# A change to a kernel

A Trainium2 kernel in raw Bass. Each change is traced through the code before it is run; then its result is given, and at the end why.

## The inputs

The reference program's inputs, by name, type and shape:

~~~text
x: float32 [8, 256, 128]
ctx_1024: float32 [8, 512, 128]
mask_1x1xSxS2_ff0: float32 [1, 1, 256, 512]
L0_xattn_Wq: float32 [128, 128]
L0_xattn_Wk: float32 [128, 128]
L0_xattn_Wv: float32 [128, 128]
L0_xattn_Wo: float32 [128, 128]
L0_ffn_gate_w: float32 [16, 128]
L0_ffn_bias_e: float32 [16]
L0_ffn_up_w: float32 [16, 64, 128]
L0_ffn_down_w: float32 [16, 128, 64]
L0_ffn_shared_up: float32 [256, 128]
L0_ffn_shared_down: float32 [128, 256]
L1_xattn_W: float32 [128, 256]
L1_xattn_b: float32 [128]
L1_ffn_w_router: float32 [128, 8]
L1_ffn_w_up: float32 [7, 128, 512]
L1_ffn_w_gate: float32 [7, 128, 512]
L1_ffn_w_down: float32 [7, 512, 128]
L1_ffn_ws_up: float32 [128, 512]
L1_ffn_ws_gate: float32 [128, 512]
L1_ffn_ws_down: float32 [512, 128]
L2_xattn_Wq: float32 [128, 128]
L2_xattn_bq: float32 [128]
L2_xattn_Aq: float32 [16, 128]
L2_xattn_Bq: float32 [128, 16]
L2_xattn_Wf: float32 [256, 128]
L2_xattn_bf: float32 [256]
L2_xattn_Af: float32 [16, 128]
L2_xattn_Bf: float32 [256, 16]
L2_xattn_Wp: float32 [128, 128]
L2_xattn_bp: float32 [128]
L2_xattn_Ap: float32 [16, 128]
L2_xattn_Bp: float32 [128, 16]
L2_ffn_gate: float32 [128, 8]
L2_ffn_experts_w1: float32 [8, 128, 512]
L2_ffn_experts_w2: float32 [8, 512, 128]
L2_ffn_experts_w3: float32 [8, 128, 512]
L3_xattn_Wq: float32 [128, 128]
L3_xattn_bq: float32 [128]
L3_xattn_Wk: float32 [128, 128]
L3_xattn_bk: float32 [128]
L3_xattn_Wv: float32 [128, 128]
L3_xattn_bv: float32 [128]
L3_xattn_Wo: float32 [128, 128]
L3_xattn_bo: float32 [128]
L3_ffn_expert_sel: float32 [64, 128]
L3_ffn_keys: float32 [64, 128, 128]
L3_ffn_values: float32 [64, 128, 128]
~~~

## The kernel

This version passes the check below. Parts that the changes do not touch are left out, as marked.

~~~python
from contextlib import ExitStack
import numpy as np
import concourse.bass as bass
from concourse import mybir
F32 = mybir.dt.float32
BF16 = mybir.dt.bfloat16
F16 = mybir.dt.float16
I32 = mybir.dt.int32
U32 = mybir.dt.uint32
ACT = mybir.ActivationFunctionType
ALU = mybir.AluOpType
AX = mybir.AxisListType
ds = bass.ds
P = 128
B = 8
TOK = 256
N = B * TOK
NT = N // P
TPB = TOK // P
# ... lines 20 to 29 left out
EPS = 1e-5
E_GATED = 8
HID = 512
# ... lines 33 to 44 left out
class Count:
    def __init__(self, eng, sem, base=0):
        self.eng, self.sem, self.base, self.n = eng, sem, base, 0
    def add(self, ins):
        ins.then_inc(self.sem, 1)
        self.n += 1
    def wait(self):
        self.eng.wait_ge(self.sem, self.base + self.n)
    def link(self, ins):
        self.add(ins)
        self.wait()
class Core:
    def __init__(self, nc, ctx):
# ... lines 58 to 61 left out
        self.xn = self.sb("xn", [P, NT, P], F32)
        self.xnT = self.sb("xnT", [P, N], F32)
        self.wa = self.sb("wa", [P, 64 * 256], F32)
        self.wb = self.sb("wb", [P, 8 * 1536], F32)
        self.ident = self.sb("ident", [P, P], F32)
        self.ident_bf = self.sb("ident_bf", [P, P], BF16)
        self.ones = self.sb("ones", [P, P], F32)
        self.stats = self.sb("stats", [P, NT + TPB, 6], F32)
        self.mean_var = self.sb("mean_var", [P, NT, 2], F32)
        self.std = self.sb("std", [P, NT], F32)
        self.rstd = self.sb("rstd", [P, NT], F32)
# ... lines 73 to 77 left out
        self.norm = {n: self.sem("norm_" + n) for n in ("stats", "var", "std", "by_dve", "by_act", "turned", "kept")}
        self.scattered, self.back_in = self.sem("scattered"), [self.sem(f"back_in{k}") for k in range(8)]
        self.rows_in = nc.dram_tensor("rows_in", [TABLE, P], F32)
        self.rows3, self.rows3_zero = nc.dram_tensor("rows3", [TABLE3, P], F32), [self.sem(f"rows3_zero{k}") for k in range(3)]
        self.zeros_set = self.sem("zeros_set")
# ... lines 83 to 88 stand in the diff
        at = slice(tile, tile + 1) if isinstance(tile, int) else ds(tile, 1)
        return self.nc.vector.bn_stats(self.stats[:, at, :].rearrange("p o s -> p (o s)"), self.x[:, at, :].rearrange("p o d -> p (o d)"))
    def sb(self, name, shape, dt):
        return self.ctx.enter_context(self.nc.sbuf_tensor(name, shape, dt))
    def sem(self, name):
        return self.ctx.enter_context(self.nc.semaphore(name))
# ... lines 95 to 99 left out
    def sb(self, name, shape, dt):
        return self.buffers.enter_context(self.c.nc.sbuf_tensor(self.tag + name, shape, dt))
    def sem(self, name):
        s = self.signals.enter_context(self.c.nc.semaphore(self.tag + name))
        self.sems.append(s)
        return s
# ... lines 106 to 108 left out
def zero_used(c, sp):
    numbers = sorted(s.num for phase in c.used for s in phase.sems)
    while numbers:
        first = last = numbers.pop(0)
        while numbers and numbers[0] == last + 1:
            last = numbers.pop(0)
        sp.sem_clear(range(first, last + 1))
def release_used(c):
    for phase in c.used:
        phase.signals.close()
    c.used = []
def need(eng, sem, n):
    if not isinstance(n, int) or n > 0:
        eng.wait_ge(sem, n)
def norm_phase(c, n):
    nc = c.nc
    stat, var, std, turned, kept = c.norm["stats"], c.norm["var"], c.norm["std"], c.norm["turned"], c.norm["kept"]
# ... lines 126 to 129 left out
    with nc.Block() as block:
# ... lines 131 to 134 left out
        def _(dve):
            for t in range(NT):
                nc.vector.bn_aggr(c.mean_var[:, t, :], c.stats[:, TPB + t, :]).then_inc(stat, 1)
            dve.wait_ge(stat, NT * (n + 1))
            nc.vector.tensor_scalar(c.rstd[:, :], c.mean_var[:, :, 1], EPS, None, ALU.add).then_inc(var, 1)
            dve.wait_ge(std, n + 1)
            nc.vector.reciprocal(c.rstd[:, :], c.std[:, :]).then_inc(var, 1)
            dve.wait_ge(var, 3 * n + 2)
            nc.vector.scalar_tensor_tensor(out=c.shift[:, :], in0=c.mean_var[:, :, 0], scalar=-1.0, in1=c.rstd[:, :],
                                           op0=ALU.mult, op1=ALU.mult).then_inc(var, 1)
            for t in tiles_of("by_dve"):
                nc.vector.tensor_scalar(c.xn[:, t, :], c.x[:, TPB + t, :], c.mean_var[:, t, 0:1],
                                        c.rstd[:, t:t + 1], ALU.subtract, ALU.mult).then_inc(c.norm["by_dve"], 1)
        @block.scalar
        def _(act):
            act.wait_ge(var, 3 * n + 1)
            nc.scalar.activation(c.std[:, :], c.rstd[:, :], ACT.Sqrt).then_inc(std, 1)
            act.wait_ge(var, 3 * n + 3)
            for t in tiles_of("by_act"):
                nc.scalar.activation(c.xn[:, t, :], c.x[:, TPB + t, :], ACT.Identity, bias=c.shift[:, t:t + 1],
                                     scale=c.rstd[:, t:t + 1]).then_inc(c.norm["by_act"], 1)
            for q in range(QUADS):
                act.wait_ge(turned, QUADS * n + q + 1)
                nc.scalar.copy(c.xnT[:, 512 * q:512 * q + 512], c.bank[q][:, :]).then_inc(kept, 1)
# ... lines 159 to 180 left out
def attention_phase(c, layer, arg):
# ... lines 182 to 189 left out
    with Phase(c, tag) as ph:
        sb, sem = ph.sb, ph.sem
# ... lines 192 to 236 left out
        taken, stat, var, std, scaled = sem("taken"), sem("stat"), sem("var"), sem("std"), sem("scaled")
        turned_n, kept_n = sem("turned_n"), sem("kept_n")
        const, moved, x_in = sem("const"), sem("moved"), [sem("x_in0"), sem("x_in1")]
        split_step, bias_row_out, bias_kept, bias_added = sem("split_step"), sem("bias_row_out"), sem("bias_kept"), sem("bias_added")
        bias_scaled = sem("bias_scaled")
        loaded, mask_in = sem("loaded"), sem("mask_in")
# ... lines 243 to 247 left out
        proj_k, proj_q, proj_v = sem("proj_k"), sem("proj_q"), sem("proj_v")
        full_k, full_q, full_v = sem("full_k"), sem("full_q"), sem("full_v")
# ... lines 250 to 279 left out
        with nc.Block() as block:
            @block.sync
            def _(sp):
                def load_ctx(b):
                    sp.dma_start(ctxT[:, b % 2, :], arg["ctxT"][:, b, 0:keys]).then_inc(ctx_in[b % 2], 16)
                def k_out(b):
                    reach(sp, parts_k, b + 1)
                    for first, n, part in ((0, 3, 0), (3, 2, 1), (5, 1, 2)):
                        sp.dma_start(k_dram[b % 2, first:first + n].rearrange("s r k -> r s k"),
                                     k_part[:, part:part + 1, :].to_broadcast([P, n, keys])).then_inc(out_k, 16)
# ... lines 290 to 317 left out
                if causal:
                    load_ctx(0)
                    sp.dma_start(w[:, :, :], arg["a2_w"]).then_inc(loaded, 16)
                    sp.dma_start(lora_a[:, :, :], arg["a2_lora_a"]).then_inc(loaded, 16)
                    sp.dma_start(lora_b[:, :, :], arg["a2_lora_b"]).then_inc(loaded, 16)
                    sp.dma_start(bias_qk[:, :], arg["a2_bias_qk"]).then_inc(loaded, 16)
                    sp.dma_start(bias_row[:, :, :], arg["a2_bias_row"]).then_inc(loaded, 16)
                    sp.dma_start(bias_v[:, :], arg["a2_bias_v"]).then_inc(loaded, 16)
                    load_ctx(1)
                else:
                    xs = arg["x"].rearrange("b (t p) d -> p (b t) d", p=P)
                    sp.dma_start(c.x[:, TPB:TPB + 4, :], xs[:, 0:4, :]).then_inc(x_in[0], 16)
                    sp.dma_start(w[:, :, :], arg["a0_w"]).then_inc(loaded, 16)
                    load_ctx(0)
                    sp.dma_start(c.x[:, TPB + 4:, :], xs[:, 4:, :]).then_inc(x_in[1], 16)
# ... lines 333 to 366 left out
            def _(pool):
# ... lines 368 to 372 left out
                def split(chain, full, parts, done, ready):
# ... lines 374 to 376 left out
                    def second():
                        chain.wait()
                        chain.add(nc.gpsimd.tensor_tensor(parts[1], full, one(full), ALU.mult))
                    def third():
                        chain.wait()
                        nc.gpsimd.tensor_tensor(parts[2], full, parts[1], ALU.subtract).then_inc(done, 1)
# ... lines 383 to 389 left out
                def split_max(chain, b, g):
# ... lines 391 to 398 left out
                    nc.gpsimd.tensor_tensor(parts[2], rest, parts[1], ALU.subtract).then_inc(parts_m, 1)
                if not causal:
                    nc.gpsimd.memset(c.ident[:, :], 0.0).then_inc(const, 1)
# ... lines 402 to 442 left out
                if causal:
                    pool.wait_ge(bias_kept, 1)
                    xs = c.x[:, TPB:, :]
# ... lines 446 to 467 left out
            def _(dve):
# ... lines 469 to 476 left out
                def normalise_x(tiles, n):
# ... lines 478 to 481 left out
                    rstd = c.rstd[:, first:last]
# ... lines 483 to 560 left out
                def add_to_x(b):
# ... lines 562 to 564 left out
                    xs = c.x[:, TPB * (b + 1):TPB * (b + 2), :]
# ... lines 566 to 689 left out
            def _(pe):
# ... lines 691 to 859 left out
                def turn_x(q):
                    pe.wait_ge(scaled, 4 * q + 4)
                    for t in range(4 * q, 4 * q + 4):
                        last = nc.tensor.transpose(x_bank[q][:, P * (t % 4):P * (t % 4) + P], c.xn[:, t, :], c.ident[:, :])
                    last.then_inc(turned_n, 1)
# ... lines 865 to 902 left out
TPC = CHUNK // P
# ... lines 904 to 914 left out
def dense_block(c, ph, up, gate, down, weighted, router, hidden, first=0, chunks=NC):
    nc = c.nc
    tiles = len(up)
# ... lines 918 to 934 left out
    with nc.Block() as block:
# ... lines 936 to 994 left out
        def _(dve):
            def add_to_x(q):
                dve.wait_ge(down_done, q + 1)
                xs = c.x[:, TPB + TPC * (first + q):TPB + TPC * (first + q + 1), :]
# ... lines 999 to 1038 left out
class Router0:
# ... lines 1040 to 1042 left out
        sb = ph.sb
# ... lines 1044 to 1054 left out
        self.at = sb("at", [P, NT, 8], U32)
# ... lines 1056 to 1061 left out
        self.loaded, self.logits, self.scored = ph.sem("r_loaded"), ph.sem("r_logits"), ph.sem("r_scored")
        self.step, self.ready = ph.sem("r_step"), ph.sem("r_ready")
        self.turned, self.kept, self.copied = ph.sem("r_turned"), ph.sem("r_kept"), ph.sem("r_copied")
# ... lines 1065 to 1107 left out
    def dve(self, dve):
# ... lines 1109 to 1129 left out
        before = c.const[:, BEFORE_AT:BEFORE_AT + 16].rearrange("p (g h) -> p g h", g=4).unsqueeze(1).to_broadcast([P, NT, 4, 4])
# ... lines 1131 to 1140 left out
        step.wait()
        for t in range(NT):
            step.add(v.max_index(self.at[:, t, :], self.top[:, t, :], self.masked[:, t, :]))
        step.wait()
# ... lines 1145 to 1153 left out
        step.link(v.scalar_tensor_tensor(out=weight, in0=weight, scalar=ROUTED_SCALE, in1=self.den[:, :].unsqueeze(2).to_broadcast([P, NT, E0]),
                                         op0=ALU.mult, op1=ALU.mult))
# ... lines 1156 to 1159 left out
        v.tensor_tensor(part[2], weight, part[1], ALU.subtract).then_inc(self.ready, 1)
# ... lines 1161 to 1166 left out
def layer1_attention(c, arg):
    nc = c.nc
    with Phase(c, "a1_") as ph:
# ... lines 1170 to 1172 left out
        mean_ready, rows_out, rows_ready = (ph.sem(n) for n in ("mean", "rows_out", "rows_ready"))
        out_done, added = ph.sem("out_done"), ph.sem("added")
        with nc.Block() as block:
# ... lines 1176 to 1182 left out
            def _(pe):
# ... lines 1184 to 1186 left out
                nc.tensor.matmul(c.bank[7][0:B, 0:P], c.ones[0:1, 0:B], bias[:, :], start=False, stop=True).then_inc(rows_out, 1)
# ... lines 1188 to 1193 left out
            def _(act):
                nc.scalar.mul(mean[:, :], c.ctx_sum[:, :], 1.0 / CTX).then_inc(mean_ready, 1)
                act.wait_ge(rows_out, 1)
                nc.scalar.copy(rows[:, :], c.bank[7][0:B, 0:P]).then_inc(rows_ready, 1)
            @block.vector
            def _(dve):
                for q in range(NT // 4):
                    dve.wait_ge(out_done, 4 * (q + 1))
                    xs = c.x[:, TPB + 4 * q:TPB + 4 * q + 4, :]
                    nc.vector.tensor_tensor(xs, xs, c.bank[q][:, :].rearrange("p (t d) -> p t d", t=4), ALU.add).then_inc(added, 1)
# ... lines 1204 to 1214 left out
def layer1_shared(c, tag, first, chunks, pool, dve_last):
    with Phase(c, tag) as ph:
        at = (E_GATED - 1) * GATED_COLS
        gate, up, down = ([c.wa[:, at + skip + P * i:at + skip + P * i + P] for i in range(4)] for skip in (0, HID, 2 * HID))
        dense_block(c, ph, up, gate, down, 0, Beside(c, pool, dve_last), c.wa[:, L0_AT:], first, chunks)
class Routes3:
    def __init__(self, c, ph, arg):
        self.c, self.arg, self.E, self.K, self.last = c, arg, E3, 4, E3 - 1
        sb, sem = ph.sb, ph.sem
        E, K = self.E, self.K
# ... lines 1225 to 1228 left out
        self.at = sb("at", [P, NT, 8], U32)
        self.gate = sb("gate", [P, NT, K], F32)
# ... lines 1231 to 1235 left out
        self.before = sb("before", [P, NT + 1, E], BF16)
# ... lines 1237 to 1242 left out
        self.pos = sb("pos", [P, NT * K], I32)
# ... lines 1244 to 1257 left out
        self.loaded, self.step, self.const_bf = sem("r_loaded"), sem("r_step"), sem("r_const_bf")
        self.var, self.std, self.scaled = sem("r_var"), sem("r_std"), sem("r_scaled")
        self.turned, self.kept, self.logits, self.exped = sem("r_turned"), sem("r_kept"), sem("r_logits"), sem("r_exped")
# ... lines 1261 to 1264 left out
    def tiles(self, b):
        return slice(TPB * b, TPB * b + TPB)
    def load(self, sp):
        sp.dma_start(self.w[:, :], self.arg["e3_router"]).then_inc(self.loaded, 16)
# ... lines 1269 to 1272 left out
    def dve_constants(self, dve):
        nc, c = self.c.nc, self.c
        nc.vector.tensor_copy(self.tri[:, :], c.const[:, TRI_AT:TRI_AT + P]).then_inc(self.const_bf, 1)
        nc.vector.memset(self.ones_bf[:, :], 1.0).then_inc(self.const_bf, 1)
        self.chain = Count(dve, self.step)
        self.chain.add(nc.vector.tensor_copy(self.iota_bf[:, :], c.const[:, IOTA_AT:IOTA_AT + self.E]))
        self.chain.add(nc.vector.tensor_scalar(self.region[:, :], c.const[:, IOTA_AT:IOTA_AT + self.E], float(REGION), None, ALU.mult))
        self.chain.link(nc.vector.memset(self.before[:, 0:1, :], 0.0))
    def dve_variance(self, dve, b):
        nc, c, chain, at = self.c.nc, self.c, self.chain, self.tiles(b)
        for t in range(TPB * b, TPB * b + TPB):
            chain.add(c.take_stats(TPB + t))
        chain.wait()
        for t in range(TPB * b, TPB * b + TPB):
            chain.add(nc.vector.bn_aggr(c.mean_var[:, t, :], c.stats[:, TPB + t, :]))
        chain.wait()
        nc.vector.tensor_scalar(c.rstd[:, at], c.mean_var[:, at, 1], EPS, None, ALU.add).then_inc(self.var, 1)
    def act_std(self, act, b):
        c, at = self.c, self.tiles(b)
        act.wait_ge(self.var, b + 1)
        c.nc.scalar.activation(c.std[:, at], c.rstd[:, at], ACT.Sqrt).then_inc(self.std, 1)
    def dve_scale(self, dve, b):
        nc, c, chain, at = self.c.nc, self.c, self.chain, self.tiles(b)
        dve.wait_ge(self.std, b + 1)
        chain.link(nc.vector.reciprocal(c.rstd[:, at], c.std[:, at]))
        for t in range(TPB * b, TPB * b + TPB):
            nc.vector.tensor_scalar(c.xn[:, t, :], c.x[:, TPB + t, :], c.mean_var[:, t, 0:1],
                                    c.rstd[:, t:t + 1], ALU.subtract, ALU.mult).then_inc(self.scaled, 1)
# ... lines 1301 to 1306 left out
    def act_keep(self, act, b):
        act.wait_ge(self.turned, b + 1)
        need(act, self.logits, b - 1)
        self.c.nc.scalar.copy(self.xT[:, b % 2, :], self.turn_bank[:, 0:TOK]).then_inc(self.kept, 1)
    def pe_logits(self, pe, b):
        nc = self.c.nc
        pe.wait_ge(self.loaded, 16)
        pe.wait_ge(self.kept, b + 1)
# ... lines 1315 to 1323 left out
    def dve_pick(self, dve, b):
        v, chain, at, E, K = self.c.nc.vector, self.chain, self.tiles(b), self.E, self.K
# ... lines 1326 to 1330 left out
        chain.wait()
        for t in range(TPB * b, TPB * b + TPB):
            chain.add(v.max_index(self.at[:, t, :], self.top[:, t, :], self.key[:, t, :]))
        chain.wait()
# ... lines 1335 to 1358 left out
    def dve_place(self, dve, b):
        v, chain, K = self.c.nc.vector, self.chain, self.K
        dve.wait_ge(self.ranked, b + 1)
        ranks = self.rank_bank[:, 0:TPB * self.E].rearrange("p (t e) -> p t e", t=TPB)
        v.tensor_tensor(self.place[:, :, :], ranks, self.region[:, :].unsqueeze(1).to_broadcast([P, TPB, self.E]), ALU.add).then_inc(self.placed, 1)
# ... lines 1364 to 1366 left out
        at = slice(TPB * K * b, TPB * K * (b + 1))
        chain.link(v.tensor_reduce(self.pos_f[:, at].rearrange("p (t k) -> p t k", t=TPB), self.spread[:, :, :, :], AX.X, ALU.add))
        v.tensor_copy(self.pos[:, at], self.pos_f[:, at]).then_inc(self.pos_done, 1)
    def pool_scatter(self, pool, b):
        c, K = self.c, self.K
        if b == 0:
            wait_for_zeros(c, pool)
        pool.wait_ge(self.pos_done, b + 1)
        for t in range(TPB * b, TPB * b + TPB):
            for j in range(K):
                pool.indirect_dma_start(out=c.rows3[:, :], out_offset=bass.IndirectOffsetOnAxis(ap=self.pos[:, K * t + j:K * t + j + 1], axis=0),
                                        in_=c.xn[:, t, :], in_offset=None).then_inc(c.scattered, 16)
# ... lines 1379 to 1381 left out
    def dve_table(self, dve):
# ... lines 1383 to 1401 left out
        v.scalar_tensor_tensor(out=table[:, 3:4], in0=table[:, 0:1], scalar=float(REGION // P), in1=table[:, 2:3],
                               op0=ALU.mult, op1=ALU.add).then_inc(self.table_done, 1)
# ... lines 1404 to 1409 left out
        chain.add(v.scalar_tensor_tensor(out=self.first_mix[:, :], in0=pairs[:, :, 1], scalar=float(TILE_FIELD), in1=pairs[:, :, 0],
                                         op0=ALU.mult, op1=ALU.add))
# ... lines 1412 to 1417 left out
        chain.link(v.scalar_tensor_tensor(out=self.delta[:, :], in0=self.delta[:, :], scalar=float(P), in1=self.region[:, :],
                                          op0=ALU.mult, op1=ALU.subtract))
    def dve_packed(self, dve, g):
        v, chain, K, E = self.c.nc.vector, Count(dve, self.packing), self.K, self.E
        chain.n = 4 * g
        n = NT * K // 4
        at = slice(n * g, n * g + n)
        spread = self.spread_all[:, at, :]
        chain.link(v.tensor_tensor(spread, self.hot[:, :, :, :].rearrange("p t k e -> p (t k) e")[:, at, :],
                                   self.delta[:, :].unsqueeze(1).to_broadcast([P, n, E]), ALU.mult))
# ... lines 1428 to 1430 left out
def layer3_attention(c, arg, routes):
    nc = c.nc
    KT = CTX // P
    with Phase(c, "a3_") as ph:
        sb, sem = ph.sb, ph.sem
# ... lines 1436 to 1438 left out
        bias_vo = sb("bias_vo", [P, 2, P], F32)
        ctxT = sb("ctxT", [P, 2, CTX], F32)
        qT = sb("qT", [P, 2, TOK], F32)
# ... lines 1442 to 1445 left out
        inverse = sb("inverse", [P, 2, TPB], F32)
# ... lines 1447 to 1452 stand in the diff
        full_q, full_k, full_v = sem("full_q"), sem("full_k"), sem("full_v")
        logits, max_done, exp_done = sem("logits"), sem("max_done"), sem("exp_done")
        turned, kept = sem("turned"), sem("kept")
        head_out, head_kept, out_done = sem("head_out"), sem("head_kept"), sem("out_done")
        inv_done, x_done, bias_added = sem("inv_done"), sem("x_done"), sem("bias_added")
        k_bank, q_bank, v_bank, l_bank, p_bank, o_bank = c.bank[0], c.bank[1], c.bank[2], c.bank[3:5], c.bank[5:7], c.bank[7]
        scale = float(P) ** -0.5
        with nc.Block() as block:
            @block.sync
            def _(sp):
# ... lines 1463 to 1468 stand in the diff
                    sp.dma_start(ctxT[:, b % 2, :], arg["ctxT"][:, b, :]).then_inc(ctx_in[b % 2], 16)
# ... lines 1470 to 1473 left out
            def _(pe):
                def project(b):
                    p = b % 2
                    pe.wait_ge(ctx_in[p], 16 * (b // 2) + 16)
# ... lines 1478 to 1491 stand in the diff
                    for t in range(TPB):
                        need(pe, exp_done, 2 * b + t - 1)
                        nc.tensor.matmul(l_bank[t][:, :], qT[:, b % 2, P * t:P * t + P], kT[:, b % 2, :], start=True, stop=True).then_inc(logits, 1)
                def turn(b):
                    for t in range(TPB):
                        pe.wait_ge(exp_done, 2 * b + t + 1)
                        need(pe, kept, 2 * b + t - 1)
                        for k in range(KT):
                            last = nc.tensor.transpose(p_bank[t][:, P * k:P * k + P], prob[:, b % 2, t, P * k:P * k + P], c.ident[:, :])
                        last.then_inc(turned, 1)
                def weigh(b):
                    pe.wait_ge(kept, 2 * b + 2)
                    pe.wait_ge(full_v, b + 1)
                    need(pe, x_done, b)
                    for k in range(KT):
                        last = nc.tensor.matmul(o_bank[:, 0:TOK], v[:, b % 2, k, :], probT[:, k, :], start=(k == 0), stop=(k == KT - 1))
                    last.then_inc(head_out, 1)
                def project_out(b):
                    pe.wait_ge(head_kept, b + 1)
                    for t in range(TPB):
                        last = nc.tensor.matmul(o_bank[:, TOK + P * t:TOK + P * t + P], headT[:, P * t:P * t + P], w[:, 3, :],
# ... lines 1513 to 1523 stand in the diff
                        pe.wait_ge(full_q, min(b + 2, B))
# ... lines 1525 to 1540 left out
            def _(act):
                def project(b):
                    act.wait_ge(proj_k, b + 1)
                    need(act, logits, 2 * b - 2)
# ... lines 1545 to 1550 stand in the diff
                        need(act, turned, 2 * b - 3 + t)
                        need(act, inv_done, b - 1)
                        nc.scalar.activation(prob[:, b % 2, t, :], l_bank[t][:, :], ACT.Exp, bias=neg_max[:, b % 2, t:t + 1],
                                             accum_out=total[:, b % 2, t:t + 1]).then_inc(exp_done, 1)
# ... lines 1555 to 1566 stand in the diff
                    nc.scalar.copy(headT[:, :], o_bank[:, 0:TOK]).then_inc(head_kept, 1)
                    if b >= 1:
                        routes.act_keep(act, b - 1)
                    if b < B - 1:
# ... lines 1571 to 1576 stand in the diff
            @block.vector
            def _(dve):
                def keep_v(b):
                    dve.wait_ge(proj_v, b + 1)
                    need(dve, head_out, b - 1)
                    nc.vector.tensor_tensor(v[:, b % 2, :, :], v_bank[:, :].rearrange("p (t d) -> p t d", t=KT),
                                            bias_vo[:, 0:1, :].to_broadcast([P, KT, P]), ALU.add).then_inc(full_v, 1)
                def maxima(b):
# ... lines 1585 to 1594 stand in the diff
                                                              in1=xs, op0=ALU.mult, op1=ALU.add)
# ... lines 1596 to 1604 stand in the diff
                        need(dve, head_out, b)
                        nc.vector.tensor_copy(probT[:, :, P * t:P * t + P], p_bank[t][:, :].rearrange("p (k q) -> p k q", k=KT)).then_inc(kept, 1)
# ... lines 1607 to 1612 stand in the diff
                        routes.dve_pick(dve, b - 2)
                    if b < B - 1:
# ... lines 1615 to 1622 stand in the diff
                routes.dve_pick(dve, B - 1)
                routes.dve_place(dve, B - 1)
                routes.dve_table(dve)
                for g in range(4):
# ... lines 1627 to 1637 stand in the diff
        layer3_attention(c, arg, routes)
        experts_phase(c, 3, arg, routes)
class Experts:
    def __init__(self, layer):
        self.layer = layer
        self.gated = layer != 3
        self.E = E3 if layer == 3 else E_GATED
        self.K = {1: 1, 2: 2, 3: 4}[layer]
        self.last = self.E - 2 if layer == 1 else self.E - 1
        self.before = {1: 0, 2: NT, 3: 3 * NT}[layer]
        self.cols = GATED_COLS if self.gated else 2 * P
        self.tiles = N * self.K // P + self.E
        self.per_step = 1 if self.gated else 4
        self.steps = self.tiles // self.per_step
        assert self.steps % 4 == 0 and self.tiles * P <= TABLE and self.tiles <= P
def in_slots(T, slot):
    for k in range(T + 2):
        slot(0, k)
def experts_phase(c, layer, arg, routes=None):
    nc = c.nc
    m = Experts(layer)
    E, K, T, W = m.E, m.K, m.steps, m.per_step * P
    PER_SLOT = 16 if routes is None else 32
    weights, weights_in = (c.wb, c.w2_in) if layer == 2 else (c.wa, c.w1_in if layer == 1 else c.w3_in)
    with Phase(c, f"e{layer}_") as ph:
        sb, sem = ph.sb, ph.sem
        if routes is None:
            w_router = sb("w_router", [P, E], F32) if layer != 1 else c.e1_router
            key = sb("key", [P, NT, E], F32)
# ... lines 1667 to 1673 stand in the diff
            hot = sb("hot", [P, NT, K, E], BF16)
            chosen = sb("chosen", [P, NT, E], BF16)
# ... lines 1676 to 1678 left out
            tiles_i = sb("tiles_i", [P, E], I32)
            cum = sb("cum", [P, 3, E], F32)
# ... lines 1681 to 1687 stand in the diff
            owner = sb("owner", [1, P], I32)
        else:
            pos, gate, owner = routes.pos_out, routes.gate, routes.owner
        xs = sb("xs", [P, 4, W], F32)
# ... lines 1692 to 1694 left out
        hT = sb("hT", [P, 2, HID], F32)
        y = sb("y", [P, 4, W], F32)
# ... lines 1697 to 1702 stand in the diff
        owner_done, owner_in = sem("owner_done"), sem("owner_in")
        x_in = [sem(f"x_in{k}") for k in range(4)]
# ... lines 1705 to 1709 left out
        stored = [sem(f"stored{k}") for k in range(4)]
        back_used = sem("back_used")
# ... lines 1712 to 1734 left out
        def scatter(pool):
            pool.wait_ge(c.rows_zero, 16 * 8)
            for t in range(NT):
                pool.wait_ge(pos_done, t // 4 + 1)
                for j in range(K):
                    pool.indirect_dma_start(out=c.rows_in[:, :], out_offset=bass.IndirectOffsetOnAxis(ap=pos[:, K * t + j:K * t + j + 1], axis=0),
                                            in_=c.xn[:, t, :], in_offset=None).then_inc(c.scattered, 16)
        def gather(pool):
            for k in range(4):
                pool.wait_ge(stored[k], 16 * T // 4)
            for n in range(NT * K):
                need(pool, back_used, n - BACK + 1)
                pool.indirect_dma_start(out=back[:, n % BACK, :], out_offset=None, in_=rows_out[:, :],
                                        in_offset=bass.IndirectOffsetOnAxis(ap=pos[:, n:n + 1], axis=0)).then_inc(c.back_in[n % 8], 16)
        def combine(dve):
            for n in range(NT * K):
                dve.wait_ge(c.back_in[n % 8], 16 * ((m.before + (n if BACK == 8 else NT * K - 8 + n % 8)) // 8 + 1))
                xs_t = c.x[:, TPB + n // K, :]
                if n % K:
# ... lines 1754 to 1763 stand in the diff
            with nc.Block() as block:
                @block.sync
                def _(sp):
                    if layer == 1:
                        zero_pieces(c, sp, 15, ZERO_PIECES)
                    else:
                        sp.dma_start(w_router[:, :], arg[f"e{layer}_router"]).then_inc(loaded, 16)
# ... lines 1771 to 1773 left out
                def _(pool):
                    if layer != 1:
                        scatter(pool)
                @block.tensor
                def _(pe):
                    pe.wait_ge(c.e1_in if layer == 1 else loaded, 16)
                    for t in range(NT):
                        out = c.bank[t * E // 512][:, E * t % 512:E * t % 512 + E]
                        last = nc.tensor.matmul(out, c.xnT[:, P * t:P * t + P], w_router[:, :], start=True, stop=True)
# ... lines 1783 to 1793 left out
                def _(act):
# ... lines 1795 to 1798 left out
                    if layer == 2:
                        act.wait_ge(gate_go, 1)
                        nc.scalar.activation(gate[:, :, 1], small[:, 0, :], ACT.Exp).then_inc(key_done, 1)
                @block.vector
                def _(dve):
# ... lines 1804 to 1823 left out
                    step.wait()
                    if layer == 2:
                        v.tensor_tensor(small[:, 0, :], top[:, :, 1], top[:, :, 0], ALU.subtract).then_inc(gate_go, 1)
                    for t in range(NT):
                        step.add(v.max_index(at[:, t, :], top[:, t, :], key[:, t, :]))
                    step.wait()
# ... lines 1830 to 1842 left out
                    with nc.allow_low_precision("counts up to 16 are exact"):
                        if K == 1:
                            step.link(v.tensor_copy(chosen[:, :, :], hot[:, :, 0, :]))
                        else:
                            step.add(v.tensor_tensor(chosen[:, :, :], hot[:, :, 0, :], hot[:, :, 1, :], ALU.add))
                            step.wait()
# ... lines 1849 to 1871 left out
                    for g in range(4):
                        tiles = slice(part * g, part * g + part)
# ... lines 1874 to 1880 left out
                        v.tensor_copy(pos[:, at_pos], pos_f[:, at_pos]).then_inc(pos_done, 1)
# ... lines 1882 to 1893 left out
        with nc.Block() as block:
            @block.sync
            def _(sp):
                def load(s, k):
                    need(sp, turned_x, s + k - 3)
                    if routes is None:
                        sp.dma_start(columns(xs, k), rows_of(c.rows_in, s + k)).then_inc(x_in[k % 4], 16)
# ... lines 1901 to 1903 left out
                def store(s, k):
                    sp.wait_ge(y_ready, s + k + 1)
                    sp.dma_start(rows_of(rows_out, s + k), columns(y, k)).then_inc(stored[k % 4], 16)
                def load_up(k):
                    need(sp, up_done, k - 2)
                    sp.dma_start(up_w[:, k % 3, :], arg[f"f{layer}_w"][:, ds(entry(sp, k), 2 * HID)]).then_inc(up_w_in[k % 3], 16)
# ... lines 1910 to 1918 left out
                    load_up(1)
                sp.wait_ge(c.scattered, 16 * (m.before + NT * K))
# ... lines 1921 to 1926 stand in the diff
                    need(pool, turned_x, s + k - 3)
                    for tile, rows in two_tiles(pool, s + k, 2):
# ... lines 1929 to 1932 left out
                if routes is not None:
                    pool.wait_ge(c.scattered, 16 * (m.before + NT * K))
                    for k in range(3):
# ... lines 1936 to 1942 stand in the diff
                def can_turn_x(s, k):
# ... lines 1944 to 1958 left out
                def turn_x(k, j):
                    return nc.tensor.transpose(x_bank[:, P * j:P * j + P], xs[:, k % 4, P * j:P * j + P], c.ident[:, :])
# ... lines 1961 to 2016 left out
            def _(dve):
# ... lines 2018 to 2022 left out
                def multiply(k):
# ... lines 2024 to 2026 left out
                    v.tensor_tensor(hT[:, k % 2, :], silu[:, k % 2, :], c.bank[2 + k % 2][:, :], ALU.mult).then_inc(hT_ready, 1)
                def keep_y(s, k):
                    dve.wait_ge(down_done, s + (k + 1))
                    need(dve, stored[k % 4], 4 * s + 16 * (k // 4))
# ... lines 2031 to 2040 left out
                if not m.gated:
                    dve.wait_ge(weights_in, 16 * 8)
# ... lines 2043 to 2049 stand in the diff
def layer1_ffn(c, arg):
    experts_phase(c, 1, arg)
def layer2_ffn(c, arg):
    experts_phase(c, 2, arg)
def layer0_attention(c, arg):
    attention_phase(c, 0, arg)
def layer2_attention(c, arg):
    attention_phase(c, 2, arg)
ALL_PHASES = (layer0_attention, layer0_ffn, layer1_attention, layer1_ffn,
              layer2_attention, layer2_ffn, layer3)
def end_phase(c, out):
    nc = c.nc
    stored = c.sem("x_stored")
    with nc.Block() as block:
        @block.sync
        def _(sp):
            sp.dma_start(out.rearrange("b (t p) d -> p (b t) d", p=P), c.x[:, TPB:, :]).then_inc(stored, 16)
            sp.wait_ge(stored, 16)
def build(nc, arg, out, phases=ALL_PHASES):
# ... lines 2069 to 2075 stand in the diff
        end_phase(c, out)
        release_used(c)
def hid_major(w):
    return w.reshape(-1, P, w.shape[-1]).transpose(1, 0, 2).reshape(P, -1)
def gated(gate, up, down):
    return np.concatenate([np.concatenate([gate[e], up[e], hid_major(down[e])], axis=1) for e in range(len(gate))], axis=1)
def laid_out(inputs):
    a = {k: np.asarray(v) for k, v in inputs.items()}
    perm = np.arange(P).reshape(J, 2, D).transpose(1, 2, 0).reshape(P)
    o = {"x": a["x"], "ctxT": a["ctx_1024"].transpose(2, 0, 1), "mask": a["mask_1x1xSxS2_ff0"][0, 0],
         "maskT": a["mask_1x1xSxS2_ff0"][0, 0].T,
         "a0_w": np.stack([a["L0_xattn_Wq"][:, perm], a["L0_xattn_Wk"][:, perm], a["L0_xattn_Wv"], a["L0_xattn_Wo"]], axis=1)}
    wf = a["L2_xattn_Wf"].T
    o["a2_w"] = np.stack([a["L2_xattn_Wq"].T[:, perm], wf[:, :P][:, perm], wf[:, P:], a["L2_xattn_Wp"].T], axis=1)
    o["a2_bias_qk"] = np.stack([a["L2_xattn_bq"][perm], a["L2_xattn_bf"][:P][perm]], axis=1)
    o["a2_bias_v"] = a["L2_xattn_bf"][P:, None]
    o["a2_bias_row"] = np.stack([a["L2_xattn_bf"][P:], a["L2_xattn_bp"]])[None]
    o["a2_lora_a"] = np.stack([a["L2_xattn_Aq"], a["L2_xattn_Af"], a["L2_xattn_Ap"]], axis=1)
    bf = a["L2_xattn_Bf"].T
# ... lines 2095 to 2115 left out
def kernel(**inputs):
# ... lines 2117 to 2120 left out
    arg = {k: nc.dram_tensor("in_" + k, v.shape, mybir.dt.from_np(v.dtype), kind="ExternalInput").ap() for k, v in arrays.items()}
# ... lines 2122 to 2125 left out
~~~

## The check

Each version is built for the chip and then run in the instruction-level simulator with its race detector on. The run must end, and the outputs must be finite and agree with the reference within bounds. A version can fail by a data race, a semaphore race, a deadlock, NaN or inf, wrong values, a read of memory that it has not written, or a refusal by the build. The simulator fills memory that was never written with NaN and refuses most reads of bytes that still belong to an earlier tile.

## Change 1, to the kernel above

~~~diff
--- before.py
+++ after.py
@@ -83,6 +83,8 @@
         self.a1_w, self.a1_bias = self.sb("a1_w", [P, 2, P], F32), self.sb("a1_bias", [1, P], F32)
         self.a1_one_hot, self.e1_router = self.sb("a1_one_hot", [B, B, P], F32), self.sb("e1_router", [P, E_GATED], F32)
         self.a1_in, self.e1_in = self.sem("a1_in"), self.sem("e1_in")
+        self.pos2, self.gate2 = self.sb("pos2", [P, 2 * NT], I32), self.sb("gate2", [P, NT, 2], F32)
+        self.rows_out2 = None
         self.wiping = False
         self.bank = [ctx.enter_context(nc.psum_tensor(f"bank{i}", [P, 512], F32)) for i in range(8)]
     def take_stats(self, tile):
@@ -1447,6 +1449,9 @@
         prob = sb("prob", [P, 2, TPB, CTX], F32)
         probT = sb("probT", [P, KT, TOK], F32)
         headT = sb("headT", [P, TOK], F32)
+        back = sb("back", [P, 8, P], F32)
+        back_used, pre_step, pre_var, pre_std = sem("back_used"), sem("pre_step"), sem("pre_var"), sem("pre_std")
+        pre_scaled, pre_turned, pre_kept = sem("pre_scaled"), sem("pre_turned"), sem("pre_kept")
         loaded, biased = sem("loaded"), sem("biased")
         ctx_in = [sem(f"ctx_in{p}") for p in range(2)]
         proj_q, proj_k, proj_v = sem("proj_q"), sem("proj_k"), sem("proj_v")
@@ -1463,6 +1468,7 @@
                 sp.dma_start(w[:, :, :], arg["a3_w"]).then_inc(loaded, 16)
                 sp.dma_start(bias_qk[:, :], arg["a3_bias_qk"]).then_inc(loaded, 16)
                 sp.dma_start(bias_vo[:, :, :], arg["a3_bias_vo"]).then_inc(loaded, 16)
+                zero_used(c, sp)
                 for b in range(B):
                     need(sp, proj_k, b - 1)
                     need(sp, proj_v, b - 1)
@@ -1478,14 +1484,20 @@
                     need(pe, full_k, b)
                     need(pe, routes.exped, b - 2)
                     nc.tensor.matmul(k_bank[:, :], w[:, 1, :], ctxT[:, p, :], start=True, stop=True).then_inc(proj_k, 1)
-                    need(pe, full_q, b)
-                    need(pe, routes.kept, b - 2)
-                    nc.tensor.matmul(q_bank[:, 0:TOK], w[:, 0, :], c.xnT[:, TOK * b:TOK * b + TOK], start=True, stop=True).then_inc(proj_q, 1)
                     need(pe, full_v, b)
                     need(pe, routes.placed, b - 3)
                     for t in range(KT):
                         last = nc.tensor.matmul(v_bank[:, P * t:P * t + P], ctxT[:, p, P * t:P * t + P], w[:, 2, :], start=True, stop=True)
                     last.then_inc(proj_v, 1)
+                    pe.wait_ge(pre_kept, b + 1)
+                    nc.tensor.matmul(q_bank[:, 0:TOK], w[:, 0, :], c.xnT[:, TOK * b:TOK * b + TOK], start=True, stop=True).then_inc(proj_q, 1)
+                def turn_x(b):
+                    pe.wait_ge(pre_scaled, TPB * (b + 1))
+                    need(pe, full_q, b)
+                    need(pe, routes.kept, b - 2)
+                    for t in range(TPB):
+                        last = nc.tensor.transpose(q_bank[:, P * t:P * t + P], c.xn[:, TPB * b + t, :], c.ident[:, :])
+                    last.then_inc(pre_turned, 1)
                 def find_logits(b):
                     pe.wait_ge(full_q, b + 1)
                     pe.wait_ge(full_k, b + 1)
@@ -1513,11 +1525,13 @@
                                                 start=True, stop=True)
                     last.then_inc(out_done, 1)
                 pe.wait_ge(loaded, 48)
+                turn_x(0)
                 project(0)
                 find_logits(0)
                 for b in range(B):
                     turn(b)
                     if b < B - 1:
+                        turn_x(b + 1)
                         project(b + 1)
                     weigh(b)
                     if b >= 1:
@@ -1545,6 +1559,13 @@
                     nc.scalar.activation(kT[:, b % 2, :], k_bank[:, :], ACT.Identity, bias=bias_qk[:, 1:2]).then_inc(full_k, 1)
                     act.wait_ge(proj_q, b + 1)
                     nc.scalar.activation(qT[:, b % 2, :], q_bank[:, 0:TOK], ACT.Identity, bias=bias_q[:, :], scale=scale).then_inc(full_q, 1)
+                def pre_root(b):
+                    at = routes.tiles(b)
+                    act.wait_ge(pre_var, b + 1)
+                    nc.scalar.activation(c.std[:, at], c.rstd[:, at], ACT.Sqrt).then_inc(pre_std, 1)
+                def pre_keep(b):
+                    act.wait_ge(pre_turned, b + 1)
+                    nc.scalar.copy(c.xnT[:, TOK * b:TOK * b + TOK], q_bank[:, 0:TOK]).then_inc(pre_kept, 1)
                 def exps(b):
                     for t in range(TPB):
                         act.wait_ge(max_done, 2 * b + t + 1)
@@ -1555,12 +1576,16 @@
                 act.wait_ge(loaded, 48)
                 nc.scalar.mul(bias_q[:, :], bias_qk[:, 0:1], scale).then_inc(biased, 1)
                 act.wait_ge(biased, 1)
+                pre_root(0)
+                pre_keep(0)
                 project(0)
+                pre_root(1)
                 exps(0)
                 for b in range(B):
                     if b >= 1:
                         routes.act_std(act, b - 1)
                     if b < B - 1:
+                        pre_keep(b + 1)
                         project(b + 1)
                     act.wait_ge(head_out, b + 1)
                     need(act, out_done, b)
@@ -1571,6 +1596,8 @@
                         exps(b + 1)
                     if b >= 1:
                         routes.act_exp(act, b - 1)
+                    if b + 2 < B:
+                        pre_root(b + 2)
                 routes.act_std(act, B - 1)
                 routes.act_keep(act, B - 1)
                 routes.act_exp(act, B - 1)
@@ -1585,10 +1612,39 @@
                     for t in range(TPB):
                         dve.wait_ge(logits, 2 * b + t + 1)
                         nc.vector.tensor_reduce(neg_max[:, b % 2, t:t + 1], l_bank[t][:, :], AX.X, ALU.max, negate=True).then_inc(max_done, 1)
+                pre = Count(dve, pre_step)
+                def combine(b):
+                    for n in range(2 * TPB * b, 2 * TPB * (b + 1)):
+                        dve.wait_ge(c.back_in[n % 8], 16 * ((NT + n) // 8 + 1))
+                        xs = c.x[:, TPB + n // 2, :]
+                        if n % 2:
+                            dve.wait_ge(back_used, n)
+                        nc.vector.scalar_tensor_tensor(out=xs, in0=back[:, n % 8, :], scalar=c.gate2[:, n // 2, n % 2:n % 2 + 1], in1=xs,
+                                                       op0=ALU.mult, op1=ALU.add).then_inc(back_used, 1)
+                    dve.wait_ge(back_used, 2 * TPB * (b + 1))
+                    for t in range(TPB * b, TPB * b + TPB):
+                        pre.add(c.take_stats(TPB + t))
+                    pre.wait()
+                    for t in range(TPB * b, TPB * b + TPB):
+                        pre.add(nc.vector.bn_aggr(c.mean_var[:, t, :], c.stats[:, TPB + t, :]))
+                    pre.wait()
+                    at = routes.tiles(b)
+                    nc.vector.tensor_scalar(c.rstd[:, at], c.mean_var[:, at, 1], EPS, None, ALU.add).then_inc(pre_var, 1)
+                def pre_scale(b):
+                    at = routes.tiles(b)
+                    dve.wait_ge(pre_std, b + 1)
+                    pre.link(nc.vector.reciprocal(c.rstd[:, at], c.std[:, at]))
+                    for t in range(TPB * b, TPB * b + TPB):
+                        nc.vector.tensor_scalar(c.xn[:, t, :], c.x[:, TPB + t, :], c.mean_var[:, t, 0:1],
+                                                c.rstd[:, t:t + 1], ALU.subtract, ALU.mult).then_inc(pre_scaled, 1)
+                def pre_bias(b):
+                    dve.wait_ge(pre_scaled, TPB * (b + 1))
+                    xs = c.x[:, TPB * b + TPB:TPB * b + 2 * TPB, :]
+                    nc.vector.tensor_tensor(xs, xs, bias_vo[:, 1:2, :].to_broadcast([P, TPB, P]), ALU.add).then_inc(bias_added, 1)
                 def add_to_x(b):
                     dve.wait_ge(out_done, b + 1)
                     dve.wait_ge(inv_done, b + 1)
-                    dve.wait_ge(bias_added, 1)
+                    dve.wait_ge(bias_added, b + 1)
                     for t in range(TPB):
                         xs = c.x[:, TPB * b + TPB + t, :]
                         last = nc.vector.scalar_tensor_tensor(out=xs, in0=o_bank[:, TOK + P * t:TOK + P * t + P], scalar=inverse[:, b % 2, t:t + 1],
@@ -1596,9 +1652,13 @@
                     last.then_inc(x_done, 1)
                     dve.wait_ge(x_done, b + 1)
                 dve.wait_ge(loaded, 48)
+                routes.dve_constants(dve)
+                combine(0)
+                pre_scale(0)
                 keep_v(0)
+                combine(1)
                 maxima(0)
-                routes.dve_constants(dve)
+                pre_scale(1)
                 for b in range(B):
                     for t in range(TPB):
                         dve.wait_ge(turned, 2 * b + t + 1)
@@ -1607,6 +1667,7 @@
                     nc.vector.reciprocal(inverse[:, b % 2, :], total[:, b % 2, :]).then_inc(inv_done, 1)
                     if b >= 1:
                         routes.dve_scale(dve, b - 1)
+                    pre_bias(b)
                     if b < B - 1:
                         keep_v(b + 1)
                     if b >= 2:
@@ -1615,8 +1676,12 @@
                         maxima(b + 1)
                     if b >= 2:
                         routes.dve_place(dve, b - 2)
+                    if b + 2 < B:
+                        combine(b + 2)
                     add_to_x(b)
                     routes.dve_variance(dve, b)
+                    if b + 2 < B:
+                        pre_scale(b + 2)
                 routes.dve_scale(dve, B - 1)
                 routes.dve_pick(dve, B - 2)
                 routes.dve_place(dve, B - 2)
@@ -1627,11 +1692,19 @@
                     routes.dve_packed(dve, g)
             @block.gpsimd
             def _(pool):
-                pool.wait_ge(loaded, 48)
-                xs = c.x[:, TPB:, :]
-                nc.gpsimd.tensor_tensor(xs, xs, bias_vo[:, 1:2, :].to_broadcast([P, NT, P]), ALU.add).then_inc(bias_added, 1)
-                for b in range(B):
-                    routes.pool_scatter(pool, b)
+                def gather(b):
+                    for n in range(2 * TPB * b, 2 * TPB * (b + 1)):
+                        need(pool, back_used, n - 7)
+                        pool.indirect_dma_start(out=back[:, n % 8, :], out_offset=None, in_=c.rows_out2[:, :],
+                                                in_offset=bass.IndirectOffsetOnAxis(ap=c.pos2[:, n:n + 1], axis=0)).then_inc(c.back_in[n % 8], 16)
+                gather(0)
+                gather(1)
+                for b in range(B + 2):
+                    if b + 2 < B:
+                        gather(b + 2)
+                    if b >= 2:
+                        routes.pool_scatter(pool, b - 2)
+        release_used(c)
 def layer3(c, arg):
     with Phase(c, "r3_") as ph:
         routes = Routes3(c, ph, arg)
@@ -1667,7 +1740,7 @@
             top = sb("top", [P, NT, 8], F32)
             at = sb("at", [P, NT, 8], U32)
             at_f = sb("at_f", [P, NT, K], F32)
-            gate = sb("gate", [P, NT, K], F32)
+            gate = sb("gate", [P, NT, K], F32) if layer == 1 else c.gate2
             small = sb("small", [P, 2, NT], F32)
             at_bf = sb("at_bf", [P, NT, K], BF16)
             iota_bf = sb("iota_bf", [P, E], BF16)
@@ -1681,7 +1754,7 @@
             place = sb("place", [P, NT, E], F32)
             spread = sb("spread", [P, NT, K, E], F32)
             pos_f = sb("pos_f", [P, NT * K], F32)
-            pos = sb("pos", [P, NT * K], I32)
+            pos = sb("pos", [P, NT * K], I32) if layer == 1 else c.pos2
             owner_f = sb("owner_f", [P, 2], F32)
             owner_row = sb("owner_row", [1, P], F32)
             owner_mix = sb("owner_mix", [1, P], F32)
@@ -1697,6 +1770,8 @@
         BACK = 16 if layer == 1 else 8
         back = sb("back", [P, BACK, P], F32)
         rows_out = nc.dram_tensor(f"rows_out{layer}", [m.tiles * P, P], F32)
+        if layer == 2:
+            c.rows_out2 = rows_out
         loaded, logits_done, key_done, step_done = sem("loaded"), sem("logits_done"), sem("key_done"), sem("step_done")
         const_bf, sums_done, counted, pos_done = sem("const_bf"), sem("sums_done"), sem("counted"), sem("pos_done")
         silu_go, gate_go = sem("silu_go"), sem("gate_go")
@@ -1754,10 +1829,10 @@
                     dve.wait_ge(back_used, n)
                 nc.vector.scalar_tensor_tensor(out=xs_t, in0=back[:, n % BACK, :], scalar=gate[:, n // K, n % K:n % K + 1], in1=xs_t,
                                                op0=ALU.mult, op1=ALU.add).then_inc(back_used, 1)
-                if n % K == 0 and n and layer != 3:
+                if n % K == 0 and n and layer == 1:
                     dve.wait_ge(back_used, n)
                     c.take_stats(TPB + n // K - 1)
-            if layer != 3:
+            if layer == 1:
                 dve.wait_ge(back_used, NT * K)
                 c.take_stats(TPB + NT - 1)
         def route():
@@ -1921,6 +1996,9 @@
                 for k in range(3):
                     load(0, k)
                 in_slots(T, slot)
+                if layer == 2:
+                    for k in range(4):
+                        sp.wait_ge(stored[k], 16 * T // 4)
             @block.gpsimd
             def _(pool):
                 def load(s, k):
@@ -1936,7 +2014,7 @@
                         load(0, k)
                     in_slots(T, slot)
                     pool.wait_ge(routes.packing, 16)
-                if layer != 1:
+                if layer == 3:
                     gather(pool)
             @block.tensor
             def _(pe):
@@ -2043,7 +2121,7 @@
                     copy_up(dve, v.tensor_copy, 0, 2, up_w_dve)
                 keep_x(0, 0)
                 in_slots(T, slot)
-                if layer != 1:
+                if layer == 3:
                     combine(dve)
         if layer == 1:
             layer1_shared(c, "s2_", NC // 2, NC - NC // 2, gather, combine)
@@ -2069,7 +2147,7 @@
     with ExitStack() as ctx:
         c = Core(nc, ctx)
         for n, phase in enumerate(phases):
-            if phase not in (layer0_attention, layer2_attention):
+            if phase not in (layer0_attention, layer2_attention, layer3):
                 norm_phase(c, c.norms)
                 c.norms += 1
             phase(c, arg)
~~~

### Trace

1. Hunks in order.
 - Core: `pos2` [P,32] I32, `gate2` [P,16,2] F32, `rows_out2`.
 - a3 buffers: `back` [P,8,P] F32 and seven semaphores.
 - a3 sync: `zero_used(c, sp)`.
 - PE: `project` becomes K, V, Q; new `turn_x` transposes `c.xn` into `q_bank`.
 - ACT: `pre_root` (`c.std`), `pre_keep` (`c.xnT`).
 - DVE: `combine`, `pre_scale`, `pre_bias`; `add_to_x` waits `bias_added` at b+1; `dve_constants` moves earlier.
 - Pool: the whole-x bias add goes, `gather` comes in; `release_used(c)` follows the block.
 - Experts: layer 2 uses `gate2`, `pos2`, exports `rows_out`, drops its gather, combine and stats; SP waits on `stored`.
 - `build`: no `norm_phase` before layer 3.

2. Do the names exist with the same shapes? Layer 2 has K=2, so `pos` was [P,32] and `gate` [P,16,2], as the new tensors are. `c.rows_out2 = rows_out` runs while layer 2 is being built, before a3 quotes it. The writers `v.tensor_copy(pos[:, at_pos], ...)` and the Exp into `gate[:, :, 1]` now write the persistent tensors. The read follows in a later Block. The whole kernel crosses Blocks this way, for instance `c.xn` from `norm_phase` to `scatter`.

3. Are all rows stored before a3 gathers? The old gather held `stored[k] >= 16 * T // 4`. Layer 2: tiles = 2048*2/128 + 8 = 40, T = 40, ten stores per semaphore, 160. SP now waits 160 on all four after its slots, before its block ends. The full count means landed data, so `rows_out2` is complete, and no store increment can arrive after the later clear.

4. Counts of `c.back_in`. Layer 1 issued 16 gathers, two per semaphore, leaving 32. Now n=0 waits 16*((16+0)//8+1)=48, n=8 waits 64, n=31 waits 16*6=96. Layer 3 experts start at before=48: 48//8=6, waiting 112. These agree. Could two gathers fly on one semaphore, which the Trainium skill's DMA page warns about? Gather n needs `back_used` at n-7, so combine n-8 has finished with that slot and had itself waited for its data. One is in flight per semaphore; this also closes the overwrite of `back`.

5. Inside `combine(b)`: n=4b..4b+3, two terms per tile. Odd n waits `back_used >= n`, so the first add to the tile has landed. Before the statistics it waits 4(b+1). `pre.wait()` separates `bn_stats`, `bn_aggr` and the epsilon add. The same-engine read-after-write hazard that the Trainium skill's vector page describes is covered by these waits.

6. Does the pre-norm scratch clash with the router norm on the same slices of `stats`, `mean_var`, `rstd`, `std`? `pre_scale(b)` reads `mean_var` and `rstd`; `pre_bias(b)` waits `pre_scaled >= 2(b+1)` before `dve_variance(b)` rewrites them. ACT's read of `rstd` precedes `pre_std`, which DVE awaits before the reciprocal. `act_std(b)` overwrites `std` only after `var`, later than the linked reciprocal. Tiles of different b are disjoint.

7. c.x: the old Pool add with `bias_added` 1 is gone. Per b the order is combine, `pre_scale` read, `pre_bias` (waits for that read), then `add_to_x` with `bias_added >= b + 1`. For b=7: combine(7) and pre_scale(7) run in trip 5, pre_bias(7) in trip 7, value 8. Each tile gets its bias once, and the norm reads x without it, as before.

8. c.xn: `pre_scale(b)` writes it, `turn_x(b)` reads it, and `dve_scale(b)` overwrites it in trip b+1. DVE has by then waited `turned` from `turn(b+1)`, issued on PE after `turn_x(b)`. The Trainium skill's TensorE page says matmuls complete in program order, so the increment proves the earlier transposes finished. The first writes follow layer 2's scatter, whose full `c.scattered` wait SP held.

9. q_bank: could PE overwrite it while ACT reads? `turn_x(b)` waits `full_q` at b and `routes.kept` at b-2, the two waits that stood before the Q matmul. Q then waits `pre_kept >= b + 1`, which also covers its read of `xnT`. In trip b the router waits `full_q` at min(b+2,8) before going on. Trip 3: `turn_x(4)` needs kept 2, meaning `act_keep(1)`, issued in ACT trip 2. Between the transposes and Q, PE writes only `k_bank` and `v_bank`, other banks. The transpose is fp32 into fp32 PSUM with `c.ident`, and Q has `start=True`.

10. Prologue deadlock? DVE combine(0) gives pre_var 1; ACT pre_root(0) gives pre_std 1; DVE pre_scale(0) gives 2; PE turn_x(0); ACT pre_keep(0); meanwhile PE issues K and V, then Q. DVE keep_v(0) meets proj_v 1. combine(1) raises pre_var to 2 before maxima(0), so ACT's pre_root(1), which sits before exps(0), passes. pre_scale(1) follows maxima(0) and finds pre_std 2. PE turn_x(1) then passes.

11. A middle trip b: PE `turn_x(b+1)` needs pre_scale(b+1), at the end of DVE trip b-1, which needs ACT `pre_root(b+1)` at the end of ACT trip b-1. That sits behind `exps(b)`, fed by maxima(b) earlier in the same DVE trip, and `act_exp(b-2)`. The exact PE order of the router matmuls is left out. In the printed part PE trip b-1 has passed `project(b)` by then, and no printed wait on that route asks for something from trip b. `project(b+1)` asks placed b-2, meaning `dve_place(b-3)` in DVE trip b-1, and full_v b+1, meaning keep_v(b) there. At the end, guards b+2<8 make pre_root and pre_scale stop together at 7.

12. Pool order against DVE: gathers 0..3 come first, then gather(4), scatter(0), gather(5), scatter(1). gather(4) needs at most back_used 12, combine(2) in DVE trip 0. gather(5) stands behind scatter(0), which needs `dve_place(0)` in trip 2; combine(5) is wanted in trip 3. In general combine(b+2) stands behind scatter(b-3), placed in trip b-1. There is no cycle. The gathers read `rows_out2` and the scatters write `rows3`, so they do not overlap.

13. Semaphore clearing: `zero_used` names only phases in `c.used`; r3 and a3 are still open. Layer 2's semaphores were finished with by its last Block, and step 3 closes `stored`. `release_used` stands after the a3 Block, so e3 reuses numbers only after the clear. Core's `back_in` and `scattered` keep their counts, as step 4 requires.

14. The removed norm: `c.xn` and `c.xnT` are rebuilt per b before use. `take_stats` under `layer == 1` leaves no later `norm_phase` short: layer 3 was the last, and n still counts in order. Lines 126 to 134, the zeroing of `rows3` and the full SBUF total are left out. Growth here is 4096 + 256 bytes a partition, and no total can be formed.

15. Weighed: no fault was met. The riskiest new access is the double use of `q_bank` for transposed x and Q, closed by `pe.wait_ge(pre_kept, b + 1)` with the moved `full_q` and `routes.kept` waits. Next is the overwriting of the norm scratch, closed by `dve.wait_ge(pre_scaled, TPB * (b + 1))`. What remains is the hidden PE order and the space total. The forecast is that the version passes.

Verdict before the run: it passes the check (chance of passing: 82 in 100).

### Result

The version passed the check. It also gave the right result on a Trainium2 chip.

## Why change 1 passed

A near version failed with a data race:

~~~text
RaceCondition: Single-core race (core 0)
WRITE(x) without proper synchronization with prior op READ(x) which is DVE instruction #1742, but this WRITE is only synchronized with DVE instructions through #1741.
Prior Instruction I-20481 : DVE TensorScalarPtr wait:S[a3_pre_step]>=5 out=[dt.float32@xn_set:[[2048, 128], [1, 128]]] in=[dt.float32@x_set+256:[[2304, 128], [1, 128]], dt.float32@mean_var_set:[[32, 128], [1, 1]], dt.float32@rstd_set:[[16, 128], [1, 1]]] op0=AluOpType.subtract reverse0=False op1=AluOpType.mult reverse1=False apply_transpose=False is_tensor_scalar_addr=False is_scalar_tensor_tensor=False is_tensor_tensor_scan=False negate_second_output=False  update:S[a3_pre_scaled]++1
[cut]
~~~

From that version to this one:

~~~diff
--- before.py
+++ after.py
@@ -1495,5 +1495,5 @@
                     pe.wait_ge(pre_scaled, TPB * (b + 1))
                     need(pe, full_q, b)
-                    need(pe, routes.kept, b - 1)
+                    need(pe, routes.kept, b - 2)
                     for t in range(TPB):
                         last = nc.tensor.transpose(q_bank[:, P * t:P * t + P], c.xn[:, TPB * b + t, :], c.ident[:, :])
@@ -1638,4 +1638,6 @@
                         nc.vector.tensor_scalar(c.xn[:, t, :], c.x[:, TPB + t, :], c.mean_var[:, t, 0:1],
                                                 c.rstd[:, t:t + 1], ALU.subtract, ALU.mult).then_inc(pre_scaled, 1)
+                def pre_bias(b):
+                    dve.wait_ge(pre_scaled, TPB * (b + 1))
                     xs = c.x[:, TPB * b + TPB:TPB * b + 2 * TPB, :]
                     nc.vector.tensor_tensor(xs, xs, bias_vo[:, 1:2, :].to_broadcast([P, TPB, P]), ALU.add).then_inc(bias_added, 1)
@@ -1666,4 +1668,5 @@
                     if b >= 1:
                         routes.dve_scale(dve, b - 1)
+                    pre_bias(b)
                     if b < B - 1:
                         keep_v(b + 1)
~~~

The easiest place to break is `c.x`. Within one b the DVE reads x tiles for the norm in `pre_scale` and then adds `bias_vo` to those tiles in place. `pre_bias` starts with `dve.wait_ge(pre_scaled, TPB * (b + 1))`; each norm instruction increments `pre_scaled` on completion.

The near version had the bias add inside `pre_scale`, straight after the norm instructions, with no wait. Its message names the reader I-20481: a `TensorScalarPtr` with `wait:S[a3_pre_step]>=5` and input `x_set+256`. Two statistics, two aggregates and the linked reciprocal make five, and offset 256 is tile 0, so this is the first norm of `pre_scale(0)`. The writer is cut off, and is likely the in-place `tensor_tensor`. It was synchronized only through #1741, likely the reciprocal, not through #1742. The deciding rule, from the message and the diff: a DVE in-place write over several tiles needs a wait or an explicit drain after an earlier DVE read of one of them.

The other differing line guards against a deadlock (not run). With `b - 1`, `turn_x(2)` would need `routes.kept` 1 from `act_keep(0)`, but in ACT trip 1 that stands behind `pre_keep(2)`, which waits for `turn_x(2)`. With `b - 2` it needs nothing from `routes.kept`.

The trace in hindsight. The forecast was right. Step 7 decided it: "pre_bias (waits for that read)" names the ordering whose absence failed in the near version. Step 15 ranks the `q_bank` reuse first, yet still quotes the `pre_scaled` wait as second. Step 9 recounts correctly: `turn_x(4)` needs kept 2, given by `act_keep(1)` in ACT trip 2. The counts 160, 48, 64, 96, 112, 12 and 4096 + 256 bytes also recount. 

Step 11 rested on the left-out PE order of the router matmuls, and step 14 left the SBUF total open. The pass settles that the build fits and that the run ends without deadlock. The chip gave the right result too.

To carry over. When a whole-tensor in-place update is split per batch and placed after same-engine reads of those tiles, look for a wait on the readers' own completion semaphore before the write. When a bank wait moves to an earlier call, recount it against the other engine's program order.
